# Retimed start-up statistics and loads, and a finer split of the first and last tiles of the second FFN product

A Trainium2 kernel in raw Bass, reviewed for correctness before it was run.

## The reference

~~~python
import numpy as np
import jax
import jax.numpy as jnp
def _softmax(x, axis=-1):
    return jax.nn.softmax(x, axis=axis)
def _gelu(x):
    return jax.nn.gelu(x, approximate=True)
def _silu(x):
    return jax.nn.silu(x)
def _sigmoid(x):
    return jax.nn.sigmoid(x)
def _layernorm(x, axis=-1, eps=1e-05):
    m = jnp.mean(x, axis=axis, keepdims=True)
    v = jnp.var(x, axis=axis, keepdims=True)
    return (x - m) / jnp.sqrt(v + eps)
def _scatter_add(tgt, idx, src, axis=0):
    return tgt.at[idx].add(src)
def _segment_sum(src, seg, n):
    return jax.ops.segment_sum(src, seg, n)
kernel_name = 'mk_flamingo_gated_d1_seqx_r2_5f55a1'
def setup_inputs(seed: int=0):
    np.random.seed(seed)
    _w = jnp.asarray
    def _rec_inputs():
        import jax
        import jax.numpy as jnp
        _rk = jax.random.key(seed)
        x = -0.000125 + 0.9999 * jax.random.normal(jax.random.fold_in(_rk, 1), (8, 512, 512), jnp.float32)
        _lenS = 512 - jax.random.randint(jax.random.fold_in(_rk, 7), (8,), 0, max(1, 512 // 4) + 1, jnp.int32)
        _lenS2 = 512 - jax.random.randint(jax.random.fold_in(_rk, 8), (8,), 0, max(1, 512 // 4) + 1, jnp.int32)
        _ctx_1024P = jax.random.normal(jax.random.fold_in(_rk, 11), (8, 16, 512), jnp.float32)
        _ctx_1024c = jax.random.dirichlet(jax.random.fold_in(_rk, 511), 0.3 * jnp.ones((16,), jnp.float32), (8, 512))
        _ctx_1024t = jnp.einsum('bsk,bkd->bsd', _ctx_1024c, _ctx_1024P)
        _ctx_1024t = _ctx_1024t * jax.lax.rsqrt(jnp.mean(jnp.square(_ctx_1024t)) + 1e-12) * 0.953939
        ctx_1024 = -1.52775e-05 + 0.999936 * (_ctx_1024t + 0.3 * jax.random.normal(jax.random.fold_in(_rk, 611), (8, 512, 512), jnp.float32))
        _g = jax.random.normal(jax.random.fold_in(_rk, 9001), (2, 1), jnp.float32)
        _g = jnp.sign(_g) * jnp.maximum(jnp.abs(_g), 1.0) + (_g == 0) * 1.0
        g_xattn = _g[0]
        g_ffn = _g[1]
        return (x, ctx_1024, g_xattn, g_ffn)
    x, ctx_1024, g_xattn, g_ffn = _rec_inputs()
    def _L0_xattn_setup():
        import jax, jax.numpy as jnp
        import numpy as np
        N_HEADS = 4
        IN_FEATURES = 512
        def _channel_attention(qm, km, vm, scale):
            b, n, c = qm.shape
            d = c // N_HEADS
            qh = qm.reshape(b, n, N_HEADS, d).transpose(0, 2, 3, 1)
            kh = km.reshape(b, n, N_HEADS, d).transpose(0, 2, 3, 1)
            vh = vm.reshape(b, n, N_HEADS, d).transpose(0, 2, 3, 1)
            scores = jnp.einsum('bhdn,bhen->bhde', qh, kh) * scale
            attn = jax.nn.softmax(scores, axis=-1)
            out = jnp.einsum('bhde,bhen->bhdn', attn, vh)
            return out.transpose(0, 3, 1, 2).reshape(b, n, c)
        key = jax.random.key(seed)
        ks = jax.random.split(key, 20)
        B, HW, C = (2, 8192, 512)
        inp = {'q': jax.random.normal(ks[0], (B, HW, C), dtype=jnp.float32), 'k': jax.random.normal(ks[1], (B, HW, C), dtype=jnp.float32), 'v': jax.random.normal(ks[2], (B, HW, C), dtype=jnp.float32)}
        names = ['wqg', 'bqg', 'wkg', 'bkg', 'wvg', 'bvg', 'wql', 'bql', 'wkl', 'bkl', 'wvl', 'bvl', 'wp', 'bp']
        for i, n in enumerate(names):
            inp[n] = jax.random.normal(ks[3 + i], (C,), dtype=jnp.float32)
        return inp
    _L0_xattn_all = _L0_xattn_setup()
    _L0_xattn_in = {k: v for k, v in _L0_xattn_all.items() if k in ('wqg', 'bqg', 'wkg', 'bkg', 'wvg', 'bvg', 'wql', 'bql', 'wkl', 'bkl', 'wvl', 'bvl', 'wp', 'bp')}
    del _L0_xattn_all
    def _L0_ffn_setup():
        import jax, jax.numpy as jnp
        import numpy as np
        QP = 127.0
        MIN_RANGE = 1e-06
        def _ste_round(x):
            return x + jax.lax.stop_gradient(jnp.round(x) - x)
        def _quant_per_tensor(x):
            scale = jnp.maximum(jnp.max(jnp.abs(x)), MIN_RANGE) / QP
            return (_ste_round(x / scale), scale)
        def _qlinear(x2d, w, b):
            xq, sx = _quant_per_tensor(x2d)
            wq, sw = _quant_per_tensor(w)
            out = jnp.matmul(xq, wq.T) + b[None, :]
            return out * (sw * sx)
        key = jax.random.key(seed)
        k = jax.random.split(key, 5)
        B, N, D, H = (8, 512, 512, 2048)
        return {'x': jax.random.normal(k[0], (B, N, D), dtype=jnp.float32), 'w1': jax.random.normal(k[1], (H, D), dtype=jnp.float32) * 0.02, 'b1': jax.random.normal(k[2], (H,), dtype=jnp.float32) * 0.02, 'w2': jax.random.normal(k[3], (D, H), dtype=jnp.float32) * 0.02, 'b2': jax.random.normal(k[4], (D,), dtype=jnp.float32) * 0.02}
    _L0_ffn_all = _L0_ffn_setup()
    _L0_ffn_in = {k: v for k, v in _L0_ffn_all.items() if k in ('w1', 'b1', 'w2', 'b2')}
    del _L0_ffn_all
    return {'x': x, 'ctx_1024': ctx_1024, 'g_xattn': g_xattn, 'g_ffn': g_ffn, 'L0_xattn_wqg': _L0_xattn_in['wqg'], 'L0_xattn_bqg': _L0_xattn_in['bqg'], 'L0_xattn_wkg': _L0_xattn_in['wkg'], 'L0_xattn_bkg': _L0_xattn_in['bkg'], 'L0_xattn_wvg': _L0_xattn_in['wvg'], 'L0_xattn_bvg': _L0_xattn_in['bvg'], 'L0_xattn_wql': _L0_xattn_in['wql'], 'L0_xattn_bql': _L0_xattn_in['bql'], 'L0_xattn_wkl': _L0_xattn_in['wkl'], 'L0_xattn_bkl': _L0_xattn_in['bkl'], 'L0_xattn_wvl': _L0_xattn_in['wvl'], 'L0_xattn_bvl': _L0_xattn_in['bvl'], 'L0_xattn_wp': _L0_xattn_in['wp'], 'L0_xattn_bp': _L0_xattn_in['bp'], 'L0_ffn_w1': _L0_ffn_in['w1'], 'L0_ffn_b1': _L0_ffn_in['b1'], 'L0_ffn_w2': _L0_ffn_in['w2'], 'L0_ffn_b2': _L0_ffn_in['b2']}
def reference(x, ctx_1024, g_xattn, g_ffn, L0_xattn_wqg, L0_xattn_bqg, L0_xattn_wkg, L0_xattn_bkg, L0_xattn_wvg, L0_xattn_bvg, L0_xattn_wql, L0_xattn_bql, L0_xattn_wkl, L0_xattn_bkl, L0_xattn_wvl, L0_xattn_bvl, L0_xattn_wp, L0_xattn_bp, L0_ffn_w1, L0_ffn_b1, L0_ffn_w2, L0_ffn_b2):
    import jax
    import jax.numpy as jnp
    def _L0_xattn_ref(q, k, v, wqg, bqg, wkg, bkg, wvg, bvg, wql, bql, wkl, bkl, wvl, bvl, wp, bp):
        import jax, jax.numpy as jnp
        import numpy as np
        N_HEADS = 4
        IN_FEATURES = 512
        def _channel_attention(qm, km, vm, scale):
            b, n, c = qm.shape
            d = c // N_HEADS
            qh = qm.reshape(b, n, N_HEADS, d).transpose(0, 2, 3, 1)
            kh = km.reshape(b, n, N_HEADS, d).transpose(0, 2, 3, 1)
            vh = vm.reshape(b, n, N_HEADS, d).transpose(0, 2, 3, 1)
            scores = jnp.einsum('bhdn,bhen->bhde', qh, kh) * scale
            attn = jax.nn.softmax(scores, axis=-1)
            out = jnp.einsum('bhde,bhen->bhdn', attn, vh)
            return out.transpose(0, 3, 1, 2).reshape(b, n, c)
        scale = IN_FEATURES ** (-0.5)
        att_global = _channel_attention(q * wqg + bqg, k * wkg + bkg, v * wvg + bvg, scale)
        att_local = _channel_attention(q * wql + bql, k * wkl + bkl, v * wvl + bvl, scale)
        att = att_global + att_local
        return 2.0 * att * wp + bp
    def _L0_ffn_ref(x, w1, b1, w2, b2):
        import jax, jax.numpy as jnp
        import numpy as np
        QP = 127.0
        MIN_RANGE = 1e-06
        def _ste_round(x):
            return x + jax.lax.stop_gradient(jnp.round(x) - x)
        def _quant_per_tensor(x):
            scale = jnp.maximum(jnp.max(jnp.abs(x)), MIN_RANGE) / QP
            return (_ste_round(x / scale), scale)
        def _qlinear(x2d, w, b):
            xq, sx = _quant_per_tensor(x2d)
            wq, sw = _quant_per_tensor(w)
            out = jnp.matmul(xq, wq.T) + b[None, :]
            return out * (sw * sx)
        B, N, D = x.shape
        h = _qlinear(x.reshape(-1, D), w1, b1)
        h = jax.nn.gelu(h, approximate=False)
        o = _qlinear(h, w2, b2)
        return o.reshape(B, N, -1)
    x = x + jnp.tanh(g_xattn[0]) * _L0_xattn_ref(_layernorm(x, axis=-1), ctx_1024, ctx_1024, L0_xattn_wqg, L0_xattn_bqg, L0_xattn_wkg, L0_xattn_bkg, L0_xattn_wvg, L0_xattn_bvg, L0_xattn_wql, L0_xattn_bql, L0_xattn_wkl, L0_xattn_bkl, L0_xattn_wvl, L0_xattn_bvl, L0_xattn_wp, L0_xattn_bp)
    x = x + jnp.tanh(g_ffn[0]) * _L0_ffn_ref(_layernorm(x, axis=-1), L0_ffn_w1, L0_ffn_b1, L0_ffn_w2, L0_ffn_b2)
    return x
_drawn_inputs = setup_inputs
def setup_inputs(seed=0):
    import zlib
    import numpy as np
    out = dict(_drawn_inputs(seed))
    spreads = {}
    factors = {}
    for name, (base, spread) in spreads.items():
        noise = np.random.default_rng([zlib.crc32(name.encode()), seed]).standard_normal(out[name].shape)
        drawn = base * np.exp(spread * noise) if base else spread * noise
        out[name] = jnp.asarray(drawn.astype(out[name].dtype))
    for name, factor in factors.items():
        out[name] = (out[name] * factor).astype(out[name].dtype)
    return out
~~~

## The kernel before

This version passed the check below.

Parts that the change does not touch are left out, as marked.

~~~python
from contextlib import ExitStack
import concourse.bass as bass
from concourse import mybir
P = 128
F32 = mybir.dt.float32
BF16 = mybir.dt.bfloat16
ALU = mybir.AluOpType
ACT = mybir.ActivationFunctionType
AX = mybir.AxisListType
EPS = 1e-5
QP = 127.0
MIN_RANGE = 1e-6
MAGIC = 12582912.0
def gated_xattn_ffn(nc, x, ctx, ctxT, gates, cols, turned, b2, rows, blocks, w1T, w2T, out):
    B, N, D = x.shape
    HID = w1T.shape[1]
    NH = D // P
    NT = N // P
    KH = HID // P
    T = B * NT
    SCALE = float(D) ** -0.5
    PIECES = 8
    PW = NH * HID // PIECES
    SLOTS = 3
    CH = 4
    CW = KH // CH * N
    SPILLED = B - SLOTS
    MAXIMA = B * CH - 2 + 2 * KH // CH
    HEAD = P + 1
# ... lines 30 to 35 left out
    spill = nc.dram_tensor("spilled_hidden", (SPILLED * CH, P, CW), F32, kind="Internal").ap()
    with ExitStack() as es:
        def sb(name, shape, dt):
            return es.enter_context(nc.sbuf_tensor(name, shape, dt))
        def sem(name):
            return es.enter_context(nc.semaphore(name))
        X = sb("X", [P, B, NT, D], F32)
# ... lines 43 to 60 left out
        Z = sb("Z", [P, 2 * NH], F32)
# ... lines 62 to 107 left out
        WQ, BQ, WV, BV = \
            [[colv[:, (4 * g + c) * NH:(4 * g + c + 1) * NH] for g in range(2)] for c in range(4)]
        WP = colv[:, 8 * NH:9 * NH]
        B1 = colv[:, 9 * NH:9 * NH + KH]
        PS = es.enter_context(nc.psum_tensor("PS", [P, 8, 512], F32))
# ... lines 113 to 118 left out
        OUT_BANK = [0, 1, 6, 7]
        def spread(bank):
            return PS[:, bank, 0:P]
        H_BANK = [0, 1, 2, 3, 6, 7]
# ... lines 123 to 152 left out
            ("o_done", "x2_done", "nm_done", "sq_done", "mxd_done"))
        early_step = sem("early_step")
        ve_done, last_ve, rstd_done = sem("ve_done"), sem("last_ve"), sem("rstd_done")
        w1_step, w1y_done, w1q_done = (sem(n) for n in ("w1_step", "w1y_done", "w1q_done"))
        w1_all, w2_all, x_all, h_all = (sem(n) for n in ("w1_all", "w2_all", "x_all", "h_all"))
        w2_step, w2y_done, w2q_done = (sem(n) for n in ("w2_step", "w2y_done", "w2q_done"))
        xs_step, xs_pow, scales = (sem(n) for n in ("xs_step", "xs_pow", "scales"))
        y_done, xq_done, xT_done, xqT_done = (sem(n) for n in ("y_done", "xq_done", "xT_done", "xqT_done"))
        h_done, gelu_done, hm_done = (sem(n) for n in ("h_done", "gelu_done", "hm_done"))
        spilled = [sem(f"spilled{s}") for s in range(SLOTS)]
        back_in = [[sem(f"back_in{s}_{c}") for c in range(CH)] for s in range(SLOTS)]
        hs_step, hscale = sem("hs_step"), sem("hscale")
        b2_done, xb_done, hy_done, hq_done = (sem(n) for n in ("b2_done", "xb_done", "hy_done", "hq_done"))
        hq_used = [sem(f"hq_used{c}") for c in range(CH - 1)]
        product_done = sem("product_done")
        out_done, stored = sem("out_done"), sem("stored")
        def loads(b):
            return 16 * (b // 2) + 16
        def wait(eng, semaphore, n):
            if n > 0:
                eng.wait_ge(semaphore, n)
        def groups(eng, body):
            for g in range(B):
                body(g, g % SLOTS, g // SLOTS, g == B - 1)
        def positions(eng, body):
            for p in range(B):
                body(p, (p + SPILLED) % B, (p + SPILLED) % SLOTS, p // SLOTS, p % 2)
        def out_parts(p, i):
            return [(0, D // 2), (D // 2, D // 2)] if isinstance(p, int) and (p, i) == (B - 1, NT - 1) else [(0, D)]
        block = es.enter_context(nc.Block())
        @block.sync
        def _(sp):
# ... lines 185 to 191 left out
            def load_cT(b):
                wait(sp, o_done, 4 * (b - 1))
                sp.dma_start(cT_sb[b % 2], ctxT[b]).then_inc(cT_in[b % 2], 16)
            def load_w1(k):
                sp.dma_start(w_stage.rearrange("p (k a n) -> p k a n", k=NH, n=PW)[:, k], w1_v[:, k]).then_inc(w1_in[k], 16)
            def load_w2(q):
                if q < PIECES - 1:
                    sp.wait_ge(w1q_done, q + 1)
                else:
                    sp.wait_ge(w1v_done, 1)
                sp.dma_start(w_stage[:, bass.ds(q * PW, PW)].rearrange("p (k n) -> p k n", n=D),
                             w2_v[q]).then_inc(w2_in[2 * q // PIECES], 16)
            sp.dma_start(X[:, 0, 0:2, :], x_v[0][:, 0:2, :]).then_inc(first_in, 16)
            sp.dma_start(X[:, 0, 2:4, :], x_v[0][:, 2:4, :]).then_inc(x_in[0], 16)
            load_k(0)
            load_x(1)
            load_w1(0)
            load_k(1)
            load_x(2)
            load_cT(0)
            load_w1(1)
            load_k(2)
            load_x(3)
            load_cT(1)
            load_w1(2)
            for b in range(2, B):
                if b + 1 < B:
                    load_k(b + 1)
                if b + 2 < B:
                    load_x(b + 2)
                load_cT(b)
                if b == 2:
                    load_w1(3)
            for q in range(PIECES):
                load_w2(q)
            for g in range(SPILLED):
                for c in range(CH):
                    sp.wait_ge(gelu_done, KH * g + (c + 1) * KH // CH + len(H_BANK))
                    sp.dma_start(spill[g * CH + c], ring[:, (g % SLOTS) * CH + c, :]).then_inc(spilled[g % SLOTS], 16)
            for p in range(B):
                if p + SLOTS < B:
                    g, s = (p + SLOTS + SPILLED) % B, (p + SPILLED) % SLOTS
                    for c in range(CH):
                        sp.wait_ge(hq_done, KH * p + (c + 1) * KH // CH)
                        if p == 0 and c == 0:
                            for n in range(SLOTS):
                                sp.wait_ge(spilled[n], 16 * CH * len(range(n, SPILLED, SLOTS)) + 1)
                        sp.dma_start(ring[:, s * CH + c, :], spill[g * CH + c]).then_inc(back_in[s][c], 16)
                if p >= 1:
                    g = (p - 1 + SPILLED) % B
# ... lines 242 to 250 left out
        def _(pool):
            for semaphore in [xqT_done, hm_done, product_done] + spilled + hq_used + [a for c in back_in for a in c]:
                pool.sem_inc(semaphore, 1)
            nc.gpsimd.memset(ident[:, :], 0.0).then_inc(zeroed, 1)
# ... lines 255 to 268 left out
            def rstd_x(b):
                pool.wait_ge(aggr_done, 4 * b + 4)
                wait(pool, q_done, 4 * b)
                nc.gpsimd.tensor_scalar(ve1[:, :], mv[:, :, 1], EPS, 1.0, ALU.add, ALU.mult).then_inc(ln_step, 1)
                nc.gpsimd.tensor_scalar(nmean1[:, :], mv[:, :, 0], -1.0, 1.0, ALU.mult, ALU.mult).then_inc(ln_step, 1)
                pool.wait_ge(ln_step, 3 * b + 2)
# ... lines 275 to 277 left out
            def key_sum(b):
                pool.wait_ge(k_in[b % 2], loads(b))
                wait(pool, sk_done, b)
                k = k_sb[b % 2]
                nc.gpsimd.tensor_tensor(ksum, k[:, 0, :, 0:P], k[:, 1, :, 0:P], ALU.add).then_inc(ks_step, 1)
                for i in range(2, NT):
                    pool.wait_ge(ks_step, 3 * b + i - 1)
                    nc.gpsimd.tensor_tensor(ksum, ksum, k[:, i, :, 0:P], ALU.add).then_inc(ks_step, 1)
            def key_rows(b):
                pool.wait_ge(kc_done, b - 1)
# ... lines 288 to 295 left out
            def rstd_out(b):
                if b < B - 1:
                    pool.wait_ge(sq_done, 4 * b + 4)
                    nc.gpsimd.tensor_scalar(ve2[:, 4 * b:4 * b + 4], ssq[:, 4 * b:4 * b + 4], 1.0 / D, EPS,
                                            ALU.mult, ALU.add).then_inc(ve_done, 1)
                if b < B - 1:
                    pool.wait_ge(ve_done, b + 1)
# ... lines 303 to 306 left out
            def quantise_w1(q):
                pool.wait_ge(w1_step, 4 * NH + 4)
                w = w_stage[:, q * PW:q * PW + PW]
                nc.gpsimd.tensor_scalar(w, w, ISW1, MAGIC, ALU.mult, ALU.add).then_inc(w1y_done, 1)
                pool.wait_ge(w1y_done, q + 1)
                nc.gpsimd.tensor_scalar(w1q[:, q * PW:q * PW + PW], w, -MAGIC, 1.0, ALU.add, ALU.mult).then_inc(w1q_done, 1)
            pool.wait_ge(consts, 9)
            for b in range(-2, B + 1):
                if b + 2 < B:
                    rstd_x(b + 2)
                if b == B - 2:
# ... lines 318 to 321 left out
                    for i in range(NT):
                        nc.gpsimd.tensor_scalar(y_first[:, i].rearrange("p k d -> p (k d)"), X[:, 0, i, :],
                                                nmean[:, i:i + 1], rstd[:, i:i + 1], ALU.add, ALU.mult).then_inc(yf_done, 1)
                if 1 <= b < B - 1:
                    key_rows(b + 1)
# ... lines 327 to 354 left out
        def _(act):
# ... lines 356 to 360 left out
            act.wait_ge(gates_in, 16)
            nc.scalar.activation(tg[:, :], tg[:, :], ACT.Tanh).then_inc(tanh_ready, 1)
            def squares(b, tiles):
                out = q_sb[0].rearrange("p i h d -> p i (h d)") if b == B - 1 else sq_sb
                if b < B - 1:
# ... lines 366 to 404 left out
            def exponentials(b):
                wait(act, t_done, b)
                wait(act, rz_done, b)
                for j in range(2 * NH):
                    act.wait_ge(s_done, 8 * b + j + 1)
                    nc.scalar.activation(E_sb[:, j, :], S_sb[:, j, :], ACT.Exp, scale=-1.0, bias=nb[:, j:j + 1],
                                         accum_out=Z[:, j:j + 1]).then_inc(exp_done, 1)
# ... lines 412 to 421 left out
            for g in range(2):
                nc.scalar.activation(bvb[:, NH * g:NH * g + NH, :],
                                     BV[g].rearrange("p (h r) -> p h r", r=1).to_broadcast([P, NH, P]),
                                     ACT.Copy).then_inc(scaled, 1)
            nc.scalar.activation(bpt, psC, ACT.Copy, scale=tg[:, 0:1]).then_inc(scaled, 1)
            for b in range(B):
                weights_out(b)
# ... lines 429 to 448 left out
            for k in (1, 3):
                nc.scalar.activation(ring[:, 3, k * N:(k + 1) * N], PS[:, 2 + k, :], ACT.Copy, scale=ISX,
                                     bias=MAGIC).then_inc(ya_done, 1)
            act.wait_ge(scales, 1)
            def group(g, s, turn, last):
                act.wait_ge(spilled[s], 16 * CH * turn + 1)
                for h in range(KH):
                    c = h // (KH // CH)
                    if h == 0:
                        act.wait_ge(hm_done, turn * (CH * SLOTS) + 1)
                    if g == 1 and h == KH // 2:
                        act.wait_ge(xT_done, 3)
                    if g == 2 and h % (KH // CH) == 0:
                        act.wait_ge(w2q_done, c + 1)
                    act.wait_ge(h_done, KH * g + h + 1)
                    nc.scalar.activation(ring[:, s * CH + c, (h % CH) * N:(h % CH + 1) * N], PS[:, hidden_bank(s, h), :], ACT.Gelu,
                                         scale=S1, bias=bias1[:, h:h + 1]).then_inc(gelu_done, 1)
            groups(act, group)
            act.wait_ge(h_done, KH * B)
            act.dma_start(b2t, b2.to_broadcast([P, D])).then_inc(b2_in, 16)
            act.wait_ge(hscale, 1)
            for k in range(2 * KH // CH):
                r = ring[:, (SPILLED % SLOTS) * CH + k // (KH // CH), k % (KH // CH) * N:(k % (KH // CH) + 1) * N]
                nc.scalar.activation(r, r, ACT.Copy, scale=ISH, bias=MAGIC).then_inc(hy_done, 1)
            def chunk(s, turn, c):
                act.wait_ge(back_in[s][c], 16 * turn + 1)
                r = ring[:, s * CH + c, :]
                nc.scalar.activation(r, r, ACT.Copy, scale=ISH, bias=MAGIC).then_inc(hy_done, KH // CH)
            def position(p, g, s, turn, par):
                for c in range(2 if p == 0 else 1, CH):
                    chunk(s, turn, c)
                if not (isinstance(p, int) and p == B - 1):
                    n = (s + 1) % SLOTS
                    chunk(n, turn + (1 if n == SPILLED % SLOTS else 0), 0)
            positions(act, position)
        @block.vector
        def _(dve):
            V = nc.vector
            dve.sem_inc(out_done, 2 * NT)
            def normalise(b):
                dve.wait_ge(nmr_done, b + 1)
                for i in (2, 3):
                    V.tensor_scalar(q_sb[b % 2][:, i].rearrange("p h d -> p (h d)"), X[:, b, i, :], rstd1[:, i:i + 1],
                                    nmr1[:, i:i + 1], ALU.mult, ALU.add).then_inc(q_done, 1)
            def statistics(b):
                for i in range(NT):
                    if i == 0:
                        dve.wait_ge(first_in if b == 0 else x_in[b], 16)
                        wait(dve, aggr_done, 4 * b)
                    if b == 0 and i == 2:
                        dve.wait_ge(x_in[0], 16)
                    V.bn_stats(st[:, i, :], X[:, b, i, :]).then_inc(bn_done, 1)
                wait(dve, nmr_done, b)
                for i in range(NT):
                    dve.wait_ge(bn_done, 4 * b + i + 1)
                    V.bn_aggr(mv[:, i, :], st[:, i, :]).then_inc(aggr_done, 1)
            def columns(b):
                dve.wait_ge(g_done, b + 1)
                wait(dve, aT_done, b)
                sums_q = psG[:, :, :, P].rearrange("p (g a) h -> p g a h", g=1).to_broadcast([P, 2, 2, 2])
                wq = colv[:, 0:8 * NH].rearrange("p (g c a h) -> p g c a h", g=2, c=4, a=2)[:, :, 0]
                V.tensor_tensor(acol[:, 0:64].rearrange("p (g r a h) -> p g r a h", g=2, a=2, h=2)[:, :, 0],
                                sums_q, wq, ALU.mult).then_inc(a_done, 1)
            def products(b):
                wait(dve, exp_done, 8 * b)
                if b == 0:
                    dve.wait_ge(scaled, 2 * NH)
                for g in range(2):
                    V.tensor_tensor(S_sb[:, NH * g:NH * g + NH, :].rearrange("p (a h) e -> p a h e", a=2),
                                    psG[:, :, :, 0:P],
                                    W2o[:, NH * g:NH * g + NH, :].rearrange("p (a h) e -> p a h e", a=2),
                                    ALU.mult).then_inc(gw_done, 1)
# ... lines 521 to 525 left out
            def scores(b):
                dve.wait_ge(r_done, b + 1)
                dve.wait_ge(gw_done, 2 * b + 2)
                for j in range(2 * NH):
                    V.tensor_tensor_reduce(S_sb[:, j, :], S_sb[:, j, :], psR[:, j, :], -SCALE, 3.0e38, ALU.add, ALU.min,
                                           nb[:, j:j + 1]).then_inc(s_done, 1)
            def largest_square(b):
                dve.wait_ge(sq_done, 4 * b + 4)
                V.tensor_reduce(mxd[:, 4 * b:4 * b + 4], sq_sb, AX.X, ALU.max).then_inc(mxd_done, 1)
            def largest_of_tiles(b, tiles):
                out = q_sb[0].rearrange("p i h d -> p i (h d)") if b == B - 1 else sq_sb
                for i in tiles:
                    dve.wait_ge(sq_done, 4 * b + i + 1)
                    mm = V.tensor_reduce(mxd[:, 4 * b + i:4 * b + i + 1], out[:, i], AX.X, ALU.max)
                if NT - 1 in tiles:
                    mm.then_inc(mxd_done, 1)
            def w1_max(pieces):
                for n in pieces:
                    dve.wait_ge(w1_in[n // 4], 16)
# ... lines 545 to 558 left out
            def quantise_last_w1():
                w = w_stage[:, (PIECES - 1) * PW:PIECES * PW]
                V.tensor_scalar(w, w, ISW1, MAGIC, ALU.mult, ALU.add).then_inc(w1_step, 1)
                dve.wait_ge(w1_step, 4 * NH + 5)
                V.tensor_scalar(w1q[:, (PIECES - 1) * PW:PIECES * PW], w, -MAGIC, 1.0, ALU.add, ALU.mult).then_inc(w1v_done, 1)
            def reciprocals(b):
                dve.wait_ge(exp_done, 8 * b + 8)
                wait(dve, rw_done, b)
                V.reciprocal(rZ[:, :], Z[:, :]).then_inc(rz_done, 1)
            def weighted(b):
# ... lines 569 to 571 left out
                for j in range(2 * NH):
                    V.tensor_scalar(E_sb[:, j, :], E_sb[:, j, :], rw[:, j:j + 1], None, ALU.mult).then_inc(en_done, 1)
            def constant_row(b):
                dve.wait_ge(scaled, 2 * NH + 3)
                dve.wait_ge(c_done, b + 1)
                wait(dve, o_done, 4 * b)
                V.tensor_tensor(c_sb, psC, bpt, ALU.add).then_inc(row_done, 1)
            def value_weights(b):
                dve.wait_ge(tn_done, 2 * b + 1)
                for h in range(NH):
                    dve.wait_ge(tl_done, NH * b + h + 1)
                    V.scalar_tensor_tensor(M_sb[b % 2][:, h, :], psT[:, h, :], WV[0][:, h:h + 1], M_sb[b % 2][:, h, :],
                                           ALU.mult, ALU.add).then_inc(m_done, 1)
            def add_product(b, tiles):
                for i in tiles:
                    dve.wait_ge(o_done, 4 * b + i + 1)
# ... lines 588 to 602 left out
            for b in range(-1, B):
# ... lines 604 to 606 left out
                    w1_max(range(10, 16))
                if b + 1 < B:
                    columns(b + 1)
                    products(b + 1)
                if 1 <= b < B - 2:
                    w1_max([b + 4])
                if b == B - 2:
                    dve.wait_ge(w1_step, 4 * NH)
                    V.tensor_reduce(W1MAX, w1max, AX.X, ALU.max).then_inc(w1_step, 1)
                if 1 <= b < B - 1:
                    largest_square(b - 1)
                if b == -1:
                    key_rows(0)
                    normalise(1)
                if b == 0:
                    key_rows(1)
                if b == B - 1:
                    largest_of_tiles(b - 1, range(NT - 1))
                    value_weights(b)
                    constant_row(b)
                    largest_of_tiles(b - 1, range(NT - 1, NT))
                    quantise_last_w1()
                elif b >= 0:
                    if b == 0:
                        statistics(2)
                    constant_row(b)
                    if b == B - 2:
                        w1_largest()
                    value_weights(b)
                    if b == B - 2:
                        w1_scale()
                if b + 1 < B:
                    scores(b + 1)
                if b == -1:
                    w1_max(range(0, 2))
                    reciprocals(0)
                    weighted(0)
                if b == 0:
                    w1_max(range(2, 4))
                if b >= 0:
                    add_product(b, range(NT - 1))
                    if b + 1 < B:
                        reciprocals(b + 1)
                    if b + 2 == B:
                        weighted(b + 1)
                    add_product(b, range(NT - 1, NT))
                    if b == 0:
                        w1_max([4])
            largest_of_tiles(B - 1, range(1))
            dve.wait_ge(ve_done, B - 1)
            dve.wait_ge(nm_done, T)
            V.reciprocal(sums[:, 0:T - 4], ve2[:, 0:T - 4]).then_inc(early_step, 1)
            dve.wait_ge(mxd_done, B - 1)
            dve.wait_ge(early_step, 1)
            V.tensor_tensor(mxd[:, 0:T - 4], mxd[:, 0:T - 4], sums[:, 0:T - 4], ALU.mult).then_inc(early_step, 1)
            largest_of_tiles(B - 1, range(1, NT))
            V.tensor_scalar(ve2[:, T - 4:T], ssq[:, T - 4:T], 1.0 / D, EPS, ALU.mult, ALU.add).then_inc(last_ve, 1)
            dve.wait_ge(last_ve, 1)
            V.reciprocal(sums[:, T - 4:T], ve2[:, T - 4:T]).then_inc(xs_step, 1)
            dve.wait_ge(mxd_done, B)
            dve.wait_ge(xs_step, 1)
            V.tensor_tensor(mxd[:, T - 4:T], mxd[:, T - 4:T], sums[:, T - 4:T], ALU.mult).then_inc(xs_step, 1)
            dve.wait_ge(early_step, 2)
# ... lines 670 to 677 left out
            def x_scale():
# ... lines 679 to 681 left out
                dve.wait_ge(xs_step, 7)
                V.tensor_scalar(bias1[:, :], B1, S1, None, ALU.mult).then_inc(scales, 1)
            def quantise_first():
                yt = ring[:, 3, :].rearrange("p (k n) -> p k n", k=NH)
                def shifted(k):
                    V.tensor_scalar(yt[:, k], PS[:, 2 + k, :], ISX, MAGIC, ALU.mult, ALU.add).then_inc(y_done, 2)
                def integers(k):
                    if k % 2 == 0:
                        dve.wait_ge(y_done, k + 2)
                    else:
                        dve.wait_ge(ya_done, (k + 1) // 2)
                    V.tensor_scalar(xqT[:, 0, k], yt[:, k], MAGIC, None, ALU.subtract).then_inc(x0_done, 1)
                dve.wait_ge(xT_done, 1)
                dve.wait_ge(o_done, 4 * B)
# ... lines 696 to 700 left out
            def quantise_x(g, s, turn):
# ... lines 702 to 707 left out
                if isinstance(g, int) and g >= SLOTS:
                    dve.wait_ge(hm_done, CH * (g - SLOTS + 1) + 1)
                dve.wait_ge(xs_step, 8)
                yt = ring[:, s * CH + 3, :].rearrange("p (i d) -> p i d", i=NT)
                xq = ring[:, s * CH + 2, 0:CW // 2].bitcast(BF16)
                for i in range(NT):
                    V.tensor_scalar(yt[:, i, :], X[:, g, i, :],
                                    nmean[:, bass.ds(4 * g + i, 1)], rstd[:, bass.ds(4 * g + i, 1)],
                                    ALU.add, ALU.mult).then_inc(y_done, 1)
                dve.wait_ge(y_done, 4 * g + 4)
                V.tensor_scalar(xq, yt.rearrange("p i d -> p (i d)"), MAGIC, MAGIC, ALU.add,
                                ALU.subtract).then_inc(xq_done, 4)
            def evacuate(g, s):
                dve.wait_ge(xT_done, g + 1)
# ... lines 722 to 736 left out
            x_scale()
            V.tensor_scalar(rstd[:, :], rstd[:, :], ISX, None, ALU.mult).then_inc(xs_step, 1)
            quantise_x(1, 1, 0)
            for k in range(CH - 1):
# ... lines 741 to 748 left out
            dve.wait_ge(w2_step, 6)
            V.tensor_scalar(SW2, W2ALL, MIN_RANGE, 1.0 / QP, ALU.max, ALU.mult).then_inc(w2_step, 1)
            dve.wait_ge(w2_step, 7)
            V.reciprocal(ISW2, SW2).then_inc(w2_step, 1)
            def group(g, s, turn, last):
                if g > 1 and not last:
# ... lines 755 to 757 left out
                if g == 0:
                    evacuate(2, 2)
                if g > 1 and not last:
                    evacuate(g + 1, (s + 1) % SLOTS)
                group_max(g, s, 2)
                group_max(g, s, 3)
            groups(dve, group)
            dve.wait_ge(hm_done, MAXIMA + 1)
            V.tensor_reduce(HMAX, hmax[:, :], AX.X, ALU.max).then_inc(hs_step, 1)
            dve.wait_ge(h_all, 1)
            V.tensor_reduce(HALL, spread(5), AX.X, ALU.max).then_inc(hs_step, 1)
            dve.wait_ge(hs_step, 2)
            V.tensor_scalar(SH, HALL, MIN_RANGE, 1.0 / QP, ALU.max, ALU.mult).then_inc(hs_step, 1)
            dve.wait_ge(hs_step, 3)
            V.reciprocal(ISH, SH).then_inc(hscale, 1)
            V.scalar_tensor_tensor(S2, SH, SW2, tg[:, 1:2], ALU.mult, ALU.mult).then_inc(hs_step, 1)
            def finish(p, g, par):
                dve.wait_ge(xb_done, 2 * p + 2)
                for i in range(NT):
                    dve.wait_ge(product_done, NT * p + i + 2)
                    for a, n in out_parts(p, i):
                        xi = X[:, g, i, a:a + n]
                        V.scalar_tensor_tensor(xi, PS[:, par * NT + i, a:a + n], S2, xi,
                                               ALU.mult, ALU.add).then_inc(out_done, 1)
            def chunk(p, s, c):
                dve.wait_ge(hy_done, KH * p + (c + 1) * KH // CH)
                if c < CH - 1:
                    dve.wait_ge(hq_used[c], p + 1)
                else:
                    dve.wait_ge(product_done, NT * p + 1)
                V.tensor_scalar(hq[:, c].rearrange("p k n -> p (k n)"), ring[:, s * CH + c, :], MAGIC, None,
                                ALU.subtract).then_inc(hq_done, KH // CH)
            for k in range(2 * KH // CH):
                c, n = k // (KH // CH), k % (KH // CH)
                dve.wait_ge(hy_done, k + 1)
                V.tensor_scalar(hq[:, c, n], ring[:, (SPILLED % SLOTS) * CH + c, n * N:(n + 1) * N], MAGIC, None,
                                ALU.subtract).then_inc(hq_done, 1)
            for c in range(2, CH - 1):
                chunk(0, SPILLED % SLOTS, c)
            dve.wait_ge(hs_step, 4)
            dve.wait_ge(b2_in, 16)
            V.tensor_scalar(b2t, b2t, S2, None, ALU.mult).then_inc(b2_done, 1)
            def add_bias(g, half):
                xg = X[:, g, 2 * half:2 * half + 2, :]
                V.tensor_tensor(xg, xg, b2t.rearrange("p (i d) -> p i d", i=1).to_broadcast([P, 2, D]),
                                ALU.add).then_inc(xb_done, 1)
            def position(p, g, s, turn, par):
                chunk(p, s, CH - 1)
                if not (isinstance(p, int) and p == B - 1):
                    for c in range(CH - 1):
                        if c < 2:
# ... lines 809 to 817 left out
        def _(pe):
            def keep_warm(n, bank=2):
                for _ in range(n):
                    nc.tensor.matmul(PS[:, bank, 0:P], ident[:, :], ident[:, :], start=True, stop=True)
            def across(bank, column):
                return nc.tensor.transpose(spread(bank), column.to_broadcast([P, P]), ident[:, :])
            def gram(b):
                pe.wait_ge(k_in[b % 2], loads(b))
                pe.wait_ge(q_done, 4 * b + 4)
                for h in range(NH):
                    if h % 2 == 0:
                        wait(pe, x2_done, 4 * (b - 2) + h // 2 + 1)
                    for i in range(NT):
                        mm = nc.tensor.matmul(psG[:, h // 2, h % 2, :], q_sb[b % 2][:, i, h, :], k_sb[b % 2][:, i, h, :],
                                              start=(i == 0), stop=(i == NT - 1))
                mm.then_inc(g_done, 1)
            def key_sums(b):
                wait(pe, s_done, 8 * b)
                pe.wait_ge(ks_step, 3 * b + 3)
                nc.tensor.matmul(psK, sel, ksum.rearrange("p h e -> p (h e)"), start=True, stop=True).then_inc(sk_done, 1)
            def turn_columns(b):
                pe.wait_ge(a_done, b + 1)
                nc.tensor.transpose(psA, acol[:, 0:64], ident[:, :]).then_inc(aT_done, 1)
            def rank_terms(b):
                pe.wait_ge(L_done, b + 1)
                pe.wait_ge(rh_done, b + 1)
                for g in range(2):
                    mm = nc.tensor.matmul(PS[:, 4 + g, :], L_sb[32 * g:32 * g + 32, :], Rh[32 * g:32 * g + 32, :],
                                          start=True, stop=True)
                mm.then_inc(r_done, 1)
            def turn_weights(b):
                wait(pe, m_done, 4 * b)
                wait(pe, tn_done, 2 * b)
                for j in range(2 * NH):
                    if j % 2 == 0:
                        pe.wait_ge(en_done, 8 * b + j + 2)
                    mm = nc.tensor.transpose(psT[:, j, :], E_sb[:, j, :], ident[:, :])
                mm.then_inc(t_done, 1)
            def constant_sums(b):
                pe.wait_ge(tn_done, 2 * b + 2)
                pe.wait_ge(scaled, 2 * NH + 3)
                wait(pe, x2_done, 4 * b)
                for h in range(NH):
                    for g in range(2):
                        mm = nc.tensor.matmul(psC[:, h * P:(h + 1) * P], bvb[:, NH * g + h, :], Tn_sb[:, NH * g + h, :],
                                              start=(g == 0), stop=(g == 1))
                mm.then_inc(c_done, 1)
            def value_product(b):
                pe.wait_ge(row_done, b + 1)
# ... lines 867 to 876 left out
                for i in range(NT):
                    for h in range(NH):
                        mm = nc.tensor.matmul(PS[:, OUT_BANK[i], h * P:(h + 1) * P], cT_sb[b % 2][:, h, i, :],
                                              M_sb[b % 2][:, h, :], start=False, stop=(h == NH - 1))
                    mm.then_inc(o_done, 1)
            pe.wait_ge(ident_ready, 1)
            keep_warm(8, 6)
            pe.wait_ge(ones_ready, 1)
            pe.wait_ge(rows_in, 16)
            for n, bank in enumerate((2, 3, 7)):
                mm = nc.tensor.matmul(PS[:, bank, :], ones[0:1, :], row_vectors[:, n * D:(n + 1) * D], start=True, stop=True)
            mm.then_inc(spread_done, 1)
            pe.wait_ge(nmr_done, 1)
            keep_warm(4, 6)
            pe.wait_ge(consts, 9)
            for b in range(-1, B):
# ... lines 893 to 899 left out
                if b >= 0:
                    turn_weights(b)
                if b == B - 1:
                    pe.wait_ge(s_done, 8 * B)
                    keep_warm(4, 4)
                if b + 1 < B:
                    key_sums(b + 1)
                    turn_columns(b + 1)
                if b >= 0:
                    constant_sums(b)
                if b == B - 2:
                    pe.wait_ge(w1_step, 4 * NH + 1)
                    across(6, W1MAX).then_inc(w1_all, 1)
                if b + 1 < B:
                    rank_terms(b + 1)
                if b == -1:
                    pe.wait_ge(s_done, 2)
                    keep_warm(2, 6)
                if b >= 0:
                    value_product(b)
            def transposes(g, s):
                if g == 1:
                    pe.wait_ge(x0_done, NH)
                pe.wait_ge(xqT_done, 2 * g - 1)
                if g == 2:
                    s = 1
                xq = ring[:, s * CH + 2, 0:CW // 2].bitcast(BF16).rearrange("p (i k d) -> p i k d", i=NT, k=NH)
                for i in range(NT):
                    pe.wait_ge(xq_done, 4 * (g - 1) + i + 1)
                    for k in range(NH):
                        mm = nc.tensor.transpose(psX[:, k, i * P:(i + 1) * P], xq[:, i, k, :], identb[:, :])
                mm.then_inc(xT_done, 1)
            pe.sem_inc(gelu_done, len(H_BANK))
            w1v = w1q[:, :].rearrange("p (k n) -> p k n", k=NH)
            pe.wait_ge(m_done, 4 * B)
            pe.wait_ge(tn_done, 2 * B)
            pe.wait_ge(s_done, 8 * B)
            for i in range(NT):
                pe.wait_ge(yf_done, i + 1)
                for k in range(NH):
                    mm = nc.tensor.transpose(PS[:, 2 + k, i * P:(i + 1) * P], y_first[:, i, k, :], ident[:, :])
            mm.then_inc(xT_done, 1)
            pe.wait_ge(x2_done, 4 * B)
            keep_warm(3, 1)
# ... lines 944 to 954 left out
            def group(g, s, turn, last):
                for h in range(KH):
# ... lines 957 to 965 left out
                    for k in range(NH):
# ... lines 967 to 970 left out
                        mm = nc.tensor.matmul(PS[:, hidden_bank(s, h), :], w1v[:, k, h * P:(h + 1) * P], xqT[:, s, k, :],
                                              start=(k == 0), stop=(k == NH - 1))
                    mm.then_inc(h_done, 1)
            groups(pe, group)
            w2v = w2q[:, :].rearrange("p (k n) -> p k n", k=KH)
# ... lines 976 to 979 left out
            pe.wait_ge(hm_done, MAXIMA)
            keep_warm(1, 4)
            pe.wait_ge(hs_step, 1)
            across(5, HMAX).then_inc(h_all, 1)
            keep_warm(4, 4)
            pe.wait_ge(hscale, 1)
            keep_warm(3, 4)
            def position(p, g, s, turn, par):
                pe.wait_ge(out_done, NT * (p + 1))
                for c in range(CH):
                    pairs = [(k, i) for k in range(KH // CH) for i in range(NT)]
                    if c == CH - 1:
                        pairs = [(k, i) for i in range(NT) for k in range(KH // CH)]
                    for k, i in pairs:
                        kk = c * (KH // CH) + k
                        if i == 0:
                            pe.wait_ge(hq_done, KH * p + kk + 1)
                        mm = nc.tensor.matmul(PS[:, par * NT + i, :], hq[:, c, k, i * P:(i + 1) * P], w2v[:, kk, :],
                                              start=(kk == 0), stop=(kk == KH - 1))
                        if kk == KH - 1:
                            mm.then_inc(product_done, 1)
                    if c < CH - 1:
                        mm.then_inc(hq_used[c], 1)
            positions(pe, position)
_OUT = ((8, 512, 512), "float32")
def kernel(**inputs):
    import numpy as np
    import concourse.bacc as bacc
    from concourse import mybir as mb
    from concourse.bass_utils import run_bass_kernel_spmd as run
    v = {n: np.asarray(a) for n, a in inputs.items()}
    B, N, D = v["x"].shape
    NH = D // P
    def vec(n):
        return v["L0_xattn_" + n]
    def col(a):
        return a.reshape(-1, P).T
    def blocks():
        m = np.zeros((2, 32, D), np.float32)
# ... lines 1019 to 1047 left out
    args = [nc.dram_tensor(n, a.shape, mb.dt.from_np(a.dtype), kind="ExternalInput").ap() for n, a in arrays.items()]
    args.append(nc.dram_tensor("out_0", _OUT[0], mb.dt.from_np(np.dtype(_OUT[1])), kind="ExternalOutput").ap())
# ... lines 1050 to 1053 left out
~~~

## The change

The change shortens the two ends of the kernel. At the start, the `w1` load and its maxima move later, and the statistics of batch 2 are cut into per-tile pieces that fill gaps on the vector engine. Around the second FFN product, the vector engine quantises the first half of the first hidden tile itself while the scalar engine does the rest, so the tensor engine can start sooner. In the last position the final output tile is computed as two column halves, so that the first half can be scaled, added and stored while the second is still being multiplied.

~~~diff
--- before.py
+++ after.py
@@ -164,8 +164,9 @@
         hs_step, hscale = sem("hs_step"), sem("hscale")
         b2_done, xb_done, hy_done, hq_done = (sem(n) for n in ("b2_done", "xb_done", "hy_done", "hq_done"))
         hq_used = [sem(f"hq_used{c}") for c in range(CH - 1)]
         product_done = sem("product_done")
+        hq_half = sem("hq_half")
         out_done, stored = sem("out_done"), sem("stored")
         def loads(b):
             return 16 * (b // 2) + 16
         def wait(eng, semaphore, n):
@@ -204,12 +205,12 @@
             sp.dma_start(X[:, 0, 0:2, :], x_v[0][:, 0:2, :]).then_inc(first_in, 16)
             sp.dma_start(X[:, 0, 2:4, :], x_v[0][:, 2:4, :]).then_inc(x_in[0], 16)
             load_k(0)
             load_x(1)
-            load_w1(0)
             load_k(1)
             load_x(2)
             load_cT(0)
+            load_w1(0)
             load_w1(1)
             load_k(2)
             load_x(3)
             load_cT(1)
@@ -467,9 +468,10 @@
             act.wait_ge(h_done, KH * B)
             act.dma_start(b2t, b2.to_broadcast([P, D])).then_inc(b2_in, 16)
             act.wait_ge(hscale, 1)
             for k in range(2 * KH // CH):
-                r = ring[:, (SPILLED % SLOTS) * CH + k // (KH // CH), k % (KH // CH) * N:(k % (KH // CH) + 1) * N]
+                r = ring[:, (SPILLED % SLOTS) * CH + k // (KH // CH),
+                         k % (KH // CH) * N + (N // 2 if k == 0 else 0):(k % (KH // CH) + 1) * N]
                 nc.scalar.activation(r, r, ACT.Copy, scale=ISH, bias=MAGIC).then_inc(hy_done, 1)
             def chunk(s, turn, c):
                 act.wait_ge(back_in[s][c], 16 * turn + 1)
                 r = ring[:, s * CH + c, :]
@@ -489,20 +491,24 @@
                 dve.wait_ge(nmr_done, b + 1)
                 for i in (2, 3):
                     V.tensor_scalar(q_sb[b % 2][:, i].rearrange("p h d -> p (h d)"), X[:, b, i, :], rstd1[:, i:i + 1],
                                     nmr1[:, i:i + 1], ALU.mult, ALU.add).then_inc(q_done, 1)
-            def statistics(b):
-                for i in range(NT):
+            def tile_statistics(b, tiles):
+                for i in tiles:
                     if i == 0:
                         dve.wait_ge(first_in if b == 0 else x_in[b], 16)
                         wait(dve, aggr_done, 4 * b)
                     if b == 0 and i == 2:
                         dve.wait_ge(x_in[0], 16)
                     V.bn_stats(st[:, i, :], X[:, b, i, :]).then_inc(bn_done, 1)
+            def joined_statistics(b):
                 wait(dve, nmr_done, b)
                 for i in range(NT):
                     dve.wait_ge(bn_done, 4 * b + i + 1)
                     V.bn_aggr(mv[:, i, :], st[:, i, :]).then_inc(aggr_done, 1)
+            def statistics(b):
+                tile_statistics(b, range(NT))
+                joined_statistics(b)
             def columns(b):
                 dve.wait_ge(g_done, b + 1)
                 wait(dve, aT_done, b)
                 sums_q = psG[:, :, :, P].rearrange("p (g a) h -> p g a h", g=1).to_broadcast([P, 2, 2, 2])
@@ -618,18 +624,19 @@
                 if b == -1:
                     key_rows(0)
                     normalise(1)
                 if b == 0:
+                    tile_statistics(2, range(3, 4))
                     key_rows(1)
+                    joined_statistics(2)
+                    w1_max([0])
                 if b == B - 1:
                     largest_of_tiles(b - 1, range(NT - 1))
                     value_weights(b)
                     constant_row(b)
                     largest_of_tiles(b - 1, range(NT - 1, NT))
                     quantise_last_w1()
                 elif b >= 0:
-                    if b == 0:
-                        statistics(2)
                     constant_row(b)
                     if b == B - 2:
                         w1_largest()
                     value_weights(b)
@@ -637,22 +644,21 @@
                         w1_scale()
                 if b + 1 < B:
                     scores(b + 1)
                 if b == -1:
-                    w1_max(range(0, 2))
+                    tile_statistics(2, range(0, 2))
                     reciprocals(0)
                     weighted(0)
-                if b == 0:
-                    w1_max(range(2, 4))
+                    tile_statistics(2, range(2, 3))
                 if b >= 0:
                     add_product(b, range(NT - 1))
                     if b + 1 < B:
                         reciprocals(b + 1)
                     if b + 2 == B:
                         weighted(b + 1)
                     add_product(b, range(NT - 1, NT))
                     if b == 0:
-                        w1_max([4])
+                        w1_max(range(1, 5))
             largest_of_tiles(B - 1, range(1))
             dve.wait_ge(ve_done, B - 1)
             dve.wait_ge(nm_done, T)
             V.reciprocal(sums[:, 0:T - 4], ve2[:, 0:T - 4]).then_inc(early_step, 1)
@@ -769,14 +775,13 @@
             dve.wait_ge(hs_step, 2)
             V.tensor_scalar(SH, HALL, MIN_RANGE, 1.0 / QP, ALU.max, ALU.mult).then_inc(hs_step, 1)
             dve.wait_ge(hs_step, 3)
             V.reciprocal(ISH, SH).then_inc(hscale, 1)
-            V.scalar_tensor_tensor(S2, SH, SW2, tg[:, 1:2], ALU.mult, ALU.mult).then_inc(hs_step, 1)
             def finish(p, g, par):
                 dve.wait_ge(xb_done, 2 * p + 2)
                 for i in range(NT):
-                    dve.wait_ge(product_done, NT * p + i + 2)
-                    for a, n in out_parts(p, i):
+                    for m, (a, n) in enumerate(out_parts(p, i)):
+                        dve.wait_ge(product_done, NT * p + i + m + 2)
                         xi = X[:, g, i, a:a + n]
                         V.scalar_tensor_tensor(xi, PS[:, par * NT + i, a:a + n], S2, xi,
                                                ALU.mult, ALU.add).then_inc(out_done, 1)
             def chunk(p, s, c):
@@ -786,12 +791,19 @@
                 else:
                     dve.wait_ge(product_done, NT * p + 1)
                 V.tensor_scalar(hq[:, c].rearrange("p k n -> p (k n)"), ring[:, s * CH + c, :], MAGIC, None,
                                 ALU.subtract).then_inc(hq_done, KH // CH)
+            dve.wait_ge(hscale, 1)
+            first_half = ring[:, (SPILLED % SLOTS) * CH, 0:N // 2]
+            V.tensor_scalar(first_half, first_half, ISH, MAGIC, ALU.mult, ALU.add).then_inc(hq_half, 1)
+            dve.wait_ge(hq_half, 1)
+            V.tensor_scalar(hq[:, 0, 0, 0:N // 2], first_half, MAGIC, None, ALU.subtract).then_inc(hq_half, 1)
+            V.scalar_tensor_tensor(S2, SH, SW2, tg[:, 1:2], ALU.mult, ALU.mult).then_inc(hs_step, 1)
             for k in range(2 * KH // CH):
                 c, n = k // (KH // CH), k % (KH // CH)
+                a = N // 2 if k == 0 else 0
                 dve.wait_ge(hy_done, k + 1)
-                V.tensor_scalar(hq[:, c, n], ring[:, (SPILLED % SLOTS) * CH + c, n * N:(n + 1) * N], MAGIC, None,
+                V.tensor_scalar(hq[:, c, n, a:N], ring[:, (SPILLED % SLOTS) * CH + c, n * N + a:(n + 1) * N], MAGIC, None,
                                 ALU.subtract).then_inc(hq_done, 1)
             for c in range(2, CH - 1):
                 chunk(0, SPILLED % SLOTS, c)
             dve.wait_ge(hs_step, 4)
@@ -911,11 +923,8 @@
                     pe.wait_ge(w1_step, 4 * NH + 1)
                     across(6, W1MAX).then_inc(w1_all, 1)
                 if b + 1 < B:
                     rank_terms(b + 1)
-                if b == -1:
-                    pe.wait_ge(s_done, 2)
-                    keep_warm(2, 6)
                 if b >= 0:
                     value_product(b)
             def transposes(g, s):
                 if g == 1:
@@ -991,16 +1000,27 @@
                     if c == CH - 1:
                         pairs = [(k, i) for i in range(NT) for k in range(KH // CH)]
                     for k, i in pairs:
                         kk = c * (KH // CH) + k
-                        if i == 0:
+                        if p == 0 and kk == 0 and i == 0:
+                            pe.wait_ge(hq_half, 2)
+                        elif p == 0 and kk == 0 and i == NT // 2:
+                            pe.wait_ge(hq_done, 1)
+                        elif i == 0:
                             pe.wait_ge(hq_done, KH * p + kk + 1)
-                        mm = nc.tensor.matmul(PS[:, par * NT + i, :], hq[:, c, k, i * P:(i + 1) * P], w2v[:, kk, :],
+                        n = out_parts(p, i)[0][1]
+                        mm = nc.tensor.matmul(PS[:, par * NT + i, 0:n], hq[:, c, k, i * P:(i + 1) * P], w2v[:, kk, 0:n],
                                               start=(kk == 0), stop=(kk == KH - 1))
                         if kk == KH - 1:
                             mm.then_inc(product_done, 1)
                     if c < CH - 1:
                         mm.then_inc(hq_used[c], 1)
+                for a, n in out_parts(p, NT - 1)[1:]:
+                    for kk in range(KH):
+                        mm = nc.tensor.matmul(PS[:, par * NT + NT - 1, a:a + n],
+                                              hq[:, kk // (KH // CH), kk % (KH // CH), (NT - 1) * P:NT * P],
+                                              w2v[:, kk, a:a + n], start=(kk == 0), stop=(kk == KH - 1))
+                    mm.then_inc(product_done, 1)
             positions(pe, position)
 _OUT = ((8, 512, 512), "float32")
 def kernel(**inputs):
     import numpy as np
~~~

## The check

The check is the build for the chip, then a run in the instruction-level simulator with its race detector on. The run must end, and the outputs must be finite and agree with the reference within bounds. The ways it can end:

A. it passes
B. a data race: two accesses to the same memory (SBUF, PSUM or DRAM) that nothing orders, a PSUM bank conflict among them
C. a semaphore race: a wait that different increments can meet, or an increment or clear that is not ordered with a wait and can change what the wait sees
D. deadlock or hang: instructions wait on each other for ever, whether the build finds the cycle, the simulator stops, or the run times out
E. NaN or inf turns up in an output or on the way
F. wrong values: finite, but they differ from the reference by more than the check allows
G. a read of memory that was never written or still holds another tile's data, or an access out of bounds
H. the build refuses the kernel: no space, an operand or instruction that the hardware rules do not allow, or a check of the builder such as low-precision accumulation
I. the chip stops the program with an error

## The review, before the run

The riskiest place is the last output tile, p = 7, i = 3, par = 1. Its accumulator is `PS[:, par * NT + i, ...]`, which is bank 7.

**Order on the tensor engine.** `n = out_parts(p, i)[0][1]` gives 256, so the main loop accumulates only columns 0:256 of bank 7. At kk = 15 it increments `product_done`. The new loop then issues 16 matmuls into `PS[:, par * NT + NT - 1, a:a + n]` with a = 256. That is the same bank and the same 128 partitions.

**Order on the vector engine.** `finish` waits for `NT * p + i + m + 2`. For m = 0 this is 33, which is 1 (Pool's initial increment) + 28 + 4, so the increment after the first half releases it. It then reads `PS[:, 7, 0:256]`. The second-half matmuls have no wait, and nothing from the vector engine holds them back. Only m = 1 (34) waits for them.

**Overlap in time.** Sixteen warm 256-column matmuls take about 16 × 109 ns ≈ 1.75 µs. The first half's last four take about 440 ns. The vector engine is then finishing i = 2 (about 660 ns) and opens bank 7 roughly 220 ns into the second half. Its read of about 390 ns lies wholly inside the write stream.

The columns are disjoint, so no value is overwritten. The Trainium skill's "PSUM — Partial Sum Buffer" page nevertheless says that two engines on one bank and quadrant collide even at disjoint columns. The second half's `start=(kk == 0)` also acts on the written-bits of the whole bank.

The older code keeps to this rule. `value_weights` waits for `tn_done`, apparently only to keep two readers out of one bank. `keep_warm(4, 4)` avoids bank 5 while `spread(5)` is read. Output tiles are otherwise released one bank at a time. Before the change, both halves of tile 3 were read only after the whole bank was done.

**Other suspicions, closed:**
- Values of the split tile: the first half is complete before the second `start` clears the bits. Clearing bits leaves data alone, and `psC` and `psG` already run successive groups in one bank.
- `hq_half`: only the vector engine increments it, to 1 and then 2. The vector engine waits for 1 and PE for 2. Tiles i = 0, 1 use columns 0:256; i = 2 waits for `hq_done` 1, which covers 256:512.
- In-place ring halves: the vector engine owns 0:256 and the scalar engine 256:512 of slot 2, chunk 0. Both follow `hscale`; the earlier maxima are covered by `hm_done` at `MAXIMA + 1`.
- The earlier first write of `hq`: the vector engine has already waited for `h_all` and all maxima, so earlier PE and ScalarE uses are behind it.
- `hs_step` still reaches 4 with the moved `S2`, and `dve.wait_ge(hs_step, 4)` still comes later. `hy_done` and `hq_done` totals are unchanged.
- `out_done`: still 8 + one per part. PE's highest wait is 32 = 8 + 24, satisfied by finishes 0–5.
- Batch-2 statistics: `bn_done` goes 9, 10, 11, 12 in order. Tile 0 waits for `aggr_done` 8, and `joined_statistics(2)` keeps `nmr_done` 2 before writing `mv`.
- `w1_max`: pieces 0, 1–4, 5–9 and 10–15 still make 16 increments, each after its own `w1_in`. `load_w1(0)` has no wait, and the loads it now stands behind (`load_k(1)`, `load_x(2)`, `load_cT(0)`) do not wait either, so moving it adds no cycle.
- The removed PE wait on `s_done` 2: `gram(1)` overwrites `psG` only after `q_done` 8. That includes `normalise(1)`, which the vector engine issues after `products(0)`.
- Shapes: a 256-column moving operand and a 256-column output in one bank are legal.

The place that deserves the least trust is bank 7 during the last `finish`. The remaining chance of a pass is that the checker compares bytes only.

A 0.13, B 0.78, C 0.02, D 0.02, E 0.01, F 0.02, G 0.01, H 0.005, I 0.005

Forecast: B

## The result

The version failed with a data race.

~~~text
PsumBankConflict: PSUM bank conflict (core 0): DVE READ(PS) and the earlier PE WRITE(PS) both use PSUM bank 7, partitions 0-31, and nothing orders them: the earlier instruction is PE instruction #1671 and engine DVE is only synchronized with PE instructions through #1655. Two engines may not access one 2048-byte PSUM bank within the same 32-partition quadrant at the same time, reads included and whether or not their bytes overlap (here partitions 0-127 on PE and 0-127 on DVE): the bank is one single-ported RAM per partition and the hardware does not arbitrate. On trn2 the NEFF runs to completion and NRT reports TRAINIUM_NC_ERROR_TYPE_PSUM_COLLISION (NRT_EXEC_COMPLETED_WITH_ERR, code 1004), a colliding read can return corrupted data and a colliding Activation or DVE write is mostly dropped; measured for every pairing of a PE write, an Activation read or write and a DVE read or write in one block, clean across quadrants and across banks. Order the two with a semaphore wait, or put them on different banks. (neuron-cc's scheduler fences such pairs, in a pass concourse does not run; Tile serializes the accesses to each PSUM bank.)
Prior Instruction I-4497 :  PE Matmult out=[dt.float32@PS_set+3840:[[4096, 128], [1, 256]]] in=[dt.bfloat16@w2q_set+7936:[[8192, 128], [1, 256]], dt.bfloat16@w1q_set+8064:[[8192, 128], [1, 128]]] start_tensor_calc=False stop_tensor_calc=True tile_size=(128, 128) tile_position=(0, 0)  update:S[product_done]++1
Current Instruction I-2292 : DVE TensorScalarPtr wait:S[product_done]>=33 out=[dt.float32@X_set+9728:[[16384, 128], [1, 256]]] in=[dt.float32@PS_set+3584:[[4096, 128], [1, 256]], dt.float32@sc_set+18:[[24, 128], [1, 1]], dt.float32@X_set+9728:[[16384, 128], [1, 256]]] op0=AluOpType.mult reverse0=False op1=AluOpType.add reverse1=False apply_transpose=False is_tensor_scalar_addr=False is_scalar_tensor_tensor=True is_tensor_tensor_scan=False negate_second_output=False  update:S[out_done]++1
~~~

## The repair

A later version passed the same check. Against the failing version:

~~~diff
--- before.py
+++ after.py
@@ -776,19 +776,19 @@
             V.tensor_scalar(SH, HALL, MIN_RANGE, 1.0 / QP, ALU.max, ALU.mult).then_inc(hs_step, 1)
             dve.wait_ge(hs_step, 3)
             V.reciprocal(ISH, SH).then_inc(hscale, 1)
             def finish(p, g, par):
                 dve.wait_ge(xb_done, 2 * p + 2)
                 for i in range(NT):
                     for m, (a, n) in enumerate(out_parts(p, i)):
                         dve.wait_ge(product_done, NT * p + i + m + 2)
                         xi = X[:, g, i, a:a + n]
-                        V.scalar_tensor_tensor(xi, PS[:, par * NT + i, a:a + n], S2, xi,
+                        V.scalar_tensor_tensor(xi, PS[:, par * NT + i if m == 0 else (1 - par) * NT, a:a + n], S2, xi,
                                                ALU.mult, ALU.add).then_inc(out_done, 1)
             def chunk(p, s, c):
                 dve.wait_ge(hy_done, KH * p + (c + 1) * KH // CH)
                 if c < CH - 1:
                     dve.wait_ge(hq_used[c], p + 1)
                 else:
                     dve.wait_ge(product_done, NT * p + 1)
                 V.tensor_scalar(hq[:, c].rearrange("p k n -> p (k n)"), ring[:, s * CH + c, :], MAGIC, None,
                                 ALU.subtract).then_inc(hq_done, KH // CH)
@@ -1009,20 +1009,21 @@
                             pe.wait_ge(hq_done, KH * p + kk + 1)
                         n = out_parts(p, i)[0][1]
                         mm = nc.tensor.matmul(PS[:, par * NT + i, 0:n], hq[:, c, k, i * P:(i + 1) * P], w2v[:, kk, 0:n],
                                               start=(kk == 0), stop=(kk == KH - 1))
                         if kk == KH - 1:
                             mm.then_inc(product_done, 1)
                     if c < CH - 1:
                         mm.then_inc(hq_used[c], 1)
                 for a, n in out_parts(p, NT - 1)[1:]:
+                    pe.wait_ge(out_done, NT * (p + 1) + 1)
                     for kk in range(KH):
-                        mm = nc.tensor.matmul(PS[:, par * NT + NT - 1, a:a + n],
+                        mm = nc.tensor.matmul(PS[:, (1 - par) * NT, a:a + n],
                                               hq[:, kk // (KH // CH), kk % (KH // CH), (NT - 1) * P:NT * P],
                                               w2v[:, kk, a:a + n], start=(kk == 0), stop=(kk == KH - 1))
                     mm.then_inc(product_done, 1)
             positions(pe, position)
 _OUT = ((8, 512, 512), "float32")
 def kernel(**inputs):
     import numpy as np
     import concourse.bacc as bacc
     from concourse import mybir as mb
~~~

## Which parts matter

Each of these was run through the same check:

- only the part of the repair at lines 785 to 785 (from `V.scalar_tensor_tensor(xi, PS[:, par * NT + i, a:a + n], S2, xi,`) of the failing version: failed with a data race, as before
- only the part of the repair at lines 1018 to 1019 (from `for kk in range(KH):`) of the failing version: passed the check

## Why

The fault is in the last trip of the second FFN product. At p = 7 the code has par = 1, and `out_parts(7, 3)` gives two column halves, so output tile i = 3 sits in bank 1 × 4 + 3 = 7.

On PE, the main loop accumulates only columns 0:256 of bank 7 and increments `product_done` at kk = 15. The new loop then issues 16 matmuls, kk = 0 to 15, to `PS[:, par * NT + NT - 1, a:a + n]` with a = 256. That is bank 7 again, with no wait in front.

On DVE, `dve.wait_ge(product_done, NT * p + i + m + 2)` gives 28 + 3 + 0 + 2 = 33 for m = 0. The count is Pool's initial 1, 28 products of positions 0 to 6, three tiles of position 7 and the first half of tile 3. So 33 is met exactly when the first half ends, and DVE may read bank 7 while PE writes its other columns.

The tool's numbers fit:
- The read starts at PS element 3584 = 7 × 512 under `wait:S[product_done]>=33`.
- The write is at 3840 = 3584 + 256.
- Its `w2q` operand starts at 7936 = 15 × 512 + 256, so it is kk = 15 of the second half.
- DVE is synchronised through #1655 and the write is #1671. The gap of 16 is the whole second half, which puts #1655 at the end of the first.

The repair has two parts. The PE part sends the second half to bank `(1 - par) * NT` = 0 and adds `pe.wait_ge(out_done, NT * (p + 1) + 1)`. That value is 33 = 8 initial + 24 parts of positions 0 to 5 + one more, which is `finish` of position 6, tile 0, the reader of bank 0 in that position. So bank 0 is free before it is written, and bank 7 has no writer while DVE reads its first half.

The DVE part makes m = 1 read from bank 0.

The runs decide which part removes the race. The DVE line alone failed as before, because PE still wrote bank 7. The PE part alone passed.

By the code, however, the PE part alone is not a cure. DVE at m = 1 would still read bank 7, columns 256:512. Position 7 no longer writes them, and the last writer there is position 5, tile 3, whose group is (5 + 5) % 8 = 2. Group 4 would get that stale product in 128 × 256 of 2,097,152 outputs, about 1.6 %. The pass therefore suggests that the bounds do not see that error; the bounds and the outputs are not shown. Both parts together are the real repair.

The `w1` loads and maxima, the batch-2 statistics, `hq_half` and the moved `S2` have nothing to do with the fault. The repaired version keeps them all and passes.

The evidence does not settle whether the added wait is needed by itself. The bank change without it was not run, and the lines that place `finish` among the DVE chunks are left out.

## On a chip

Yes, it would do harm wherever the two accesses overlap in time, and nothing in the code keeps them apart. The Trainium skill's "PSUM — Partial Sum Buffer" page reports that a TensorE write and a VectorE read on one bank and quadrant raise the collision error even at disjoint columns, and that colliding reads mostly get wrong data; the tool message names the same error and says that a colliding read can return corrupted data. No chip run of this kernel is shown.

## The review in hindsight

The review was right. The step that decided it was to put the new wait into numbers, "For m = 0 this is 33", and to ask what PE may do after that increment: "The second-half matmuls have no wait, and nothing from the vector engine holds them back." It then applied the rule by bank and quadrant instead of stopping at "The columns are disjoint, so no value is overwritten."

The tool confirmed the bank, the wait value and the sixteen unordered matmuls. The review's time estimate was not needed for the verdict, since the check asks for an ordering. The tool does not confirm that estimate either: it names the last matmul of the second half as the earlier access. No other flaw shows in the review. It also recorded that PE's highest wait on `out_done` is met by finishes 0 to 5, so that wait alone does not cover `finish` of position 6, the reader of bank 0; the repair adds a wait that does.

## What to carry to other kernels

When an output tile is split so that one piece is evacuated while the next is computed, check the PSUM bank and not the columns: pieces that share a bank and a 32-partition quadrant still need an order between the engines. If a piece moves to another bank, find that bank's previous reader and its semaphore value, and change the writer's and the reader's index together. Work out the indices by hand as well: here the run with only the writer moved passed, although by the code the reader then takes a stale half tile.
